# Router bookkeeping: the per-expert token marks move from GpSimd to the Vector engine, with the running count left on GpSimd

A Trainium2 kernel in raw Bass, reviewed for correctness before it was run.

## The reference

~~~python
import numpy as np
import jax
import jax.numpy as jnp
def _softmax(x, axis=-1):
    return jax.nn.softmax(x, axis=axis)
def _gelu(x):
    return jax.nn.gelu(x, approximate=True)
def _silu(x):
    return jax.nn.silu(x)
def _sigmoid(x):
    return jax.nn.sigmoid(x)
def _layernorm(x, axis=-1, eps=1e-05):
    m = jnp.mean(x, axis=axis, keepdims=True)
    v = jnp.var(x, axis=axis, keepdims=True)
    return (x - m) / jnp.sqrt(v + eps)
def _scatter_add(tgt, idx, src, axis=0):
    return tgt.at[idx].add(src)
def _segment_sum(src, seg, n):
    return jax.ops.segment_sum(src, seg, n)
kernel_name = 'mk_seq_preln_d1_jaxref_r8_7ce3b1'
def setup_inputs(seed: int=0):
    np.random.seed(seed)
    _w = jnp.asarray
    def _L0_attn_setup():
        import jax, jax.numpy as jnp
        import numpy as np
        B, T, D, H = (4, 256, 128, 16)
        HEAD_DIM = D // H
        LOCAL_WINDOW = 64
        def _rotate_half(t):
            t1, t2 = jnp.split(t, 2, axis=-1)
            return jnp.concatenate([-t2, t1], axis=-1)
        def _apply_rope(q, k):
            Tq, d = (q.shape[2], q.shape[3])
            half = d // 2
            theta = 1.0 / 10000.0 ** (jnp.arange(half, dtype=jnp.float32) / half)
            pos = jnp.arange(Tq, dtype=jnp.float32)
            freqs = pos[:, None] * theta[None, :]
            freqs = jnp.concatenate([freqs, freqs], axis=-1)
            cos = jnp.cos(freqs)[None, None]
            sin = jnp.sin(freqs)[None, None]
            q = q * cos + _rotate_half(q) * sin
            k = k * cos + _rotate_half(k) * sin
            return (q, k)
        key = jax.random.key(seed)
        k1, k2, k3 = jax.random.split(key, 3)
        x = jax.random.normal(k1, (B, T, D), dtype=jnp.float32)
        Wqkv = jax.random.normal(k2, (D, 3 * D), dtype=jnp.float32) * 0.02
        Wout = jax.random.normal(k3, (D, D), dtype=jnp.float32) * 0.02
        return {'x': x, 'Wqkv': Wqkv, 'Wout': Wout}
    _L0_attn_in = _L0_attn_setup()
    def _L0_ffn_setup():
        import jax, jax.numpy as jnp
        import numpy as np
        B, S, D = (2, 256, 128)
        E, G, K = (32, 8, 4)
        H, SH = (256, 256)
        CAP_FACTOR = 1.25
        def _l2norm(v):
            n = jnp.linalg.norm(v, axis=-1, keepdims=True)
            return v / jnp.maximum(n, 1e-12)
        key = jax.random.key(seed)
        ks = jax.random.split(key, 10)
        x = jax.random.normal(ks[0], (B, S, D), jnp.float32)
        group_centroids = jax.random.normal(ks[1], (G, D), jnp.float32) * 0.02
        expert_centroids = jax.random.normal(ks[2], (E, D), jnp.float32) * 0.02
        bias = jnp.zeros((E,), jnp.float32)
        sd_in = 1.0 / np.sqrt(D).astype(np.float32)
        sd_h = 1.0 / np.sqrt(H).astype(np.float32)
        wg = jax.random.normal(ks[3], (E, D, H), jnp.float32) * sd_in
        wu = jax.random.normal(ks[4], (E, D, H), jnp.float32) * sd_in
        wd = jax.random.normal(ks[5], (E, H, D), jnp.float32) * sd_h
        sg = jax.random.normal(ks[6], (D, SH), jnp.float32) * sd_in
        su = jax.random.normal(ks[7], (D, SH), jnp.float32) * sd_in
        sd_w = jax.random.normal(ks[8], (SH, D), jnp.float32) * sd_h
        return dict(x=x, group_centroids=group_centroids, expert_centroids=expert_centroids, bias=bias, wg=wg, wu=wu, wd=wd, sg=sg, su=su, sd=sd_w)
    _L0_ffn_in = _L0_ffn_setup()
    _d = {'L0_attn_x': _L0_attn_in['x'], 'L0_attn_Wqkv': _L0_attn_in['Wqkv'], 'L0_attn_Wout': _L0_attn_in['Wout'], 'L0_ffn_group_centroids': _L0_ffn_in['group_centroids'], 'L0_ffn_expert_centroids': _L0_ffn_in['expert_centroids'], 'L0_ffn_bias': _L0_ffn_in['bias'], 'L0_ffn_wg': _L0_ffn_in['wg'], 'L0_ffn_wu': _L0_ffn_in['wu'], 'L0_ffn_wd': _L0_ffn_in['wd'], 'L0_ffn_sg': _L0_ffn_in['sg'], 'L0_ffn_su': _L0_ffn_in['su'], 'L0_ffn_sd': _L0_ffn_in['sd']}
    _x0 = _d['L0_attn_x']
    _d['L0_attn_x'] = jax.random.normal(jax.random.fold_in(jax.random.key(seed), 1), (4, 1024, 128), dtype=_x0.dtype)
    del _x0
    return _d
def reference(L0_attn_x, L0_attn_Wqkv, L0_attn_Wout, L0_ffn_group_centroids, L0_ffn_expert_centroids, L0_ffn_bias, L0_ffn_wg, L0_ffn_wu, L0_ffn_wd, L0_ffn_sg, L0_ffn_su, L0_ffn_sd):
    def _L0_attn_ref(x, Wqkv, Wout):
        import jax, jax.numpy as jnp
        import numpy as np
        B, T, D, H = (4, 256, 128, 16)
        HEAD_DIM = D // H
        LOCAL_WINDOW = 64
        def _rotate_half(t):
            t1, t2 = jnp.split(t, 2, axis=-1)
            return jnp.concatenate([-t2, t1], axis=-1)
        def _apply_rope(q, k):
            Tq, d = (q.shape[2], q.shape[3])
            half = d // 2
            theta = 1.0 / 10000.0 ** (jnp.arange(half, dtype=jnp.float32) / half)
            pos = jnp.arange(Tq, dtype=jnp.float32)
            freqs = pos[:, None] * theta[None, :]
            freqs = jnp.concatenate([freqs, freqs], axis=-1)
            cos = jnp.cos(freqs)[None, None]
            sin = jnp.sin(freqs)[None, None]
            q = q * cos + _rotate_half(q) * sin
            k = k * cos + _rotate_half(k) * sin
            return (q, k)
        Bx, Tx, C = x.shape
        h, d, w = (H, HEAD_DIM, LOCAL_WINDOW)
        qkv = x @ Wqkv
        q, k, v = jnp.split(qkv, 3, axis=-1)
        q = q.reshape(Bx, Tx, h, d).transpose(0, 2, 1, 3)
        k = k.reshape(Bx, Tx, h, d).transpose(0, 2, 1, 3)
        v = v.reshape(Bx, Tx, h, d).transpose(0, 2, 1, 3)
        q, k = _apply_rope(q, k)
        idx = jnp.arange(Tx)
        dist = idx[None, :] - idx[:, None]
        allowed = (dist <= 0) & (dist >= -(w - 1))
        scores = jnp.einsum('bhqd,bhkd->bhqk', q, k) / jnp.sqrt(jnp.float32(d))
        scores = jnp.where(allowed[None, None], scores, -jnp.inf)
        weights = jax.nn.softmax(scores, axis=-1)
        out = jnp.einsum('bhqk,bhkd->bhqd', weights, v)
        out = out.transpose(0, 2, 1, 3).reshape(Bx, Tx, C)
        return out @ Wout
    def _L0_ffn_ref(x, group_centroids, expert_centroids, bias, wg, wu, wd, sg, su, sd):
        import jax, jax.numpy as jnp
        import numpy as np
        B, S, D = (2, 256, 128)
        E, G, K = (32, 8, 4)
        H, SH = (256, 256)
        CAP_FACTOR = 1.25
        def _l2norm(v):
            n = jnp.linalg.norm(v, axis=-1, keepdims=True)
            return v / jnp.maximum(n, 1e-12)
        b, s, d = x.shape
        xf = x.reshape(-1, d)
        N = xf.shape[0]
        shared = jax.nn.silu(xf @ sg) * (xf @ su) @ sd
        xn = _l2norm(xf)
        group_scores = xn @ _l2norm(group_centroids).T
        n_top_groups = max(1, G // 2)
        _, top_group_idx = jax.lax.top_k(group_scores, n_top_groups)
        expert_scores = xn @ _l2norm(expert_centroids).T + bias
        expert_to_group = jnp.arange(E) // (E // G)
        sel = jnp.zeros((N, G), xf.dtype).at[jnp.arange(N)[:, None], top_group_idx].set(1.0)
        group_mask = sel[:, expert_to_group]
        masked = expert_scores * group_mask + (1.0 - group_mask) * -1000000000.0
        top_scores, top_idx = jax.lax.top_k(masked, K)
        gates = jax.nn.softmax(top_scores, axis=-1)
        capacity = max(1, int(N / E * K * CAP_FACTOR))
        flat_e = top_idx.reshape(-1)
        flat_g = gates.reshape(-1)
        tok = jnp.repeat(jnp.arange(N), K)
        onehot = jax.nn.one_hot(flat_e, E, dtype=jnp.int32)
        pos = jnp.cumsum(onehot, axis=0)[jnp.arange(N * K), flat_e] - 1
        keep = pos < capacity
        e_s = jnp.where(keep, flat_e, E)
        p_s = jnp.where(keep, pos, 0)
        buf = jnp.zeros((E + 1, capacity, d), xf.dtype).at[e_s, p_s].set(xf[tok])[:E]
        h = jax.nn.silu(jnp.einsum('ecd,edh->ech', buf, wg)) * jnp.einsum('ecd,edh->ech', buf, wu)
        out_e = jnp.einsum('ech,ehd->ecd', h, wd)
        gathered = out_e[flat_e, jnp.minimum(pos, capacity - 1)]
        contrib = gathered * (flat_g * keep.astype(xf.dtype))[:, None]
        routed = jnp.zeros_like(xf).at[tok].add(contrib)
        return (shared + routed).reshape(b, s, d)
    x = L0_attn_x
    x = x + _L0_attn_ref(_layernorm(x, axis=-1), L0_attn_Wqkv, L0_attn_Wout)
    x = x + _L0_ffn_ref(_layernorm(x, axis=-1), L0_ffn_group_centroids, L0_ffn_expert_centroids, L0_ffn_bias, L0_ffn_wg, L0_ffn_wu, L0_ffn_wd, L0_ffn_sg, L0_ffn_su, L0_ffn_sd)
    return x
_drawn_inputs = setup_inputs
def setup_inputs(seed=0):
    import zlib
    import numpy as np
    out = dict(_drawn_inputs(seed))
    spreads = {'L0_ffn_bias': (0.0, 0.1)}
    factors = {}
    for name, (base, spread) in spreads.items():
        noise = np.random.default_rng([zlib.crc32(name.encode()), seed]).standard_normal(out[name].shape)
        drawn = base * np.exp(spread * noise) if base else spread * noise
        out[name] = jnp.asarray(drawn.astype(out[name].dtype))
    for name, factor in factors.items():
        out[name] = (out[name] * factor).astype(out[name].dtype)
    return out
~~~

## The kernel before

This version passed the check below.

Parts that the change does not touch are left out, as marked.

~~~python
from collections import namedtuple
from contextlib import ExitStack
import concourse.bass as bass
from concourse import mybir
F32 = mybir.dt.float32
F32R = mybir.dt.float32r
BF16 = mybir.dt.bfloat16
U32 = mybir.dt.uint32
ALU = mybir.AluOpType
ACT = mybir.ActivationFunctionType
AX = mybir.AxisListType
P = 128
H, DH, WIN = 16, 8, 64
HALF = DH // 2
STRIP = 64
NS = P // STRIP
NG = H // NS
NPART = 6
Q_SLOTS = ((0, 1, 3), (3, 1, 2), (5, 1, 1))
K_SLOTS = ((1, 2, 3), (0, 4, 2), (2, 1, 1))
PEN_ROW = NPART * DH
PW = 2 * P
NX = 4
NU = PW // P * H // 4
NEG = -1e30
NE, NGR, TOPG, TOPK = 32, 8, 4, 4
EPG = NE // NGR
FF = 256
EPS = 1e-5
# ... lines 30 to 32 left out
def constants(N, T):
# ... lines 34 to 40 left out
    kb = np.arange(P)[None, :]
    head_rows = np.zeros((P, NG), np.float32)
    for s in range(NS):
        for part in range(2):
            head_rows[STRIP * s + part * NG:STRIP * s + (part + 1) * NG] = np.eye(NG)
    fields = {
# ... lines 47 to 50 left out
        "head_rows": head_rows,
        "zero": np.zeros((P, 1)),
        "pen": np.where(p % STRIP == PEN_ROW, NEG, 0.0)[:, None],
        "numbers": np.tile(np.arange(NE), (P, 1)),
        "first": np.tile(np.arange(NE) * (cap // P), (P, 1)),
        "limit": np.tile((np.arange(NE) + 1) * cap, (P, 1)),
# ... lines 57 to 65 left out
def block_kernel(nc, x, w_qkv, w_out, group_c, expert_c, bias, w_g, w_u, w_d, s_g, s_u, s_d, const, out, where, cap):
    BT, T, D = x.shape
    N = BT * T
    NT = N // P
    NP = N // PW
    NSLOT = NE * cap
    ST = cap // P
    ROW = D + 2
    OOB = float(1 << 20)
    QK_SCALE = float(DH) ** -0.5
    CH = cap // 2
    TAB = where["cos"][0]
    NM = N // 512
    DRAIN = 3
    EARLY = 6
    NR = 16
    CSTEPS = 2
    SUMS = NT // 2
    PE_SUMS = tuple(range(2, SUMS, 3))
    DVE_SUMS = tuple(q for q in range(SUMS) if q not in PE_SUMS)
    GROUPS = ((0, 2), (2, 4), (4, 12), (12, 20), (20, 28), (28, 32))
    def group_of(n):
        return [g for g, (first, last) in enumerate(GROUPS) if first <= 2 * n < last][0]
    NB = 3
    NZERO = 32
    FILL_ROWS = (0, 64, P)
    NFILL = 16
    FIRST_FILLS = 0
    assert FILL_ROWS[1] * ST >= PW
    assert D == P and cap % P == 0 and NT % 2 == 0 and H * DH == D and T % PW == 0 and T // PW == NX
    x_v = x.rearrange("b (t p) d -> p (b t) d", p=P)
    out_v = out.rearrange("b (t p) d -> p (b t) d", p=P)
    slots_d = nc.dram_tensor("expert_slots", [NSLOT, ROW], F32, kind="Internal").ap()
    pairs_d = nc.dram_tensor("pair_results", [N * TOPK, D], F32, kind="Internal").ap()
    q_d = nc.dram_tensor("rotated_queries", [NP, NPART, DH, NS, NG * PW], BF16, kind="Internal").ap()
    k_d = nc.dram_tensor("rotated_keys", [NP, NPART, DH, NS, NG * (WIN + PW)], BF16, kind="Internal").ap()
    slots_v = slots_d.rearrange("(e p j) c -> e p (j c)", p=P, j=ST)
    pairs_v = pairs_d.rearrange("(p t k) d -> t p (k d)", p=P, k=TOPK)
    with ExitStack() as ctx:
        def sb(name, shape, dt=F32, stack=None):
            return (stack or ctx).enter_context(nc.sbuf_tensor(name, shape, dt))
        def sem(name):
            return ctx.enter_context(nc.semaphore(name))
        bank_pairs = [ctx.enter_context(nc.psum_tensor(f"banks{i}", [P, 2, 512], F32)) for i in range(4)]
# ... lines 110 to 136 left out
        mhalf = sb("mhalf", [P, 8])
        powers = sb("powers", [P, 3, 2])
        st1 = sb("st1", [P, NT, 6])
        st2 = sb("st2", [P, 2, 6])
        mv1 = sb("mv1", [P, NT, 2])
        mv2 = sb("mv2", [P, 2, 2, 2])
        ve1 = sb("ve1", [P, NT])
        pn = sb("pn", [P, NT])
        off1 = sb("off1", [P, NT])
        pin = sb("pin", [P, 3, 2])
        pout = sb("pout", [P, 2, 3, 2])
        off2 = sb("off2", [P, 2])
        unit = sb("unit", [P, 2])
        xn = sb("xn", [P, 2, D])
        ta = sb("ta", [P, 2, PW])
        tb = sb("tb", [P, 2, PW])
        rr = sb("rr", [P, 2, PW])
        r1 = sb("r1", [P, 2, PW])
        parts = sb("parts", [P, 2, 3, 2, WIN + PW], BF16)
        tabs = sb("tabs", [P, 2, T])
        mx = sb("mx", [P, 2, NS, NG])
        mp = sb("mp", [P, 2, NS, STRIP], BF16)
        pvT = sb("pvT", [P, 2, 512])
        rec = sb("rec", [P, 2, H])
        on = sb("on", [P, 2, D])
        oT = sb("oT", [P, PW])
        xfe = sb("xfe", [P, NB, 2, TOPK, ROW])
        sc = sb("sc", [P, 2, NGR + NE])
        es = sb("es", [P, 2, NE])
        es2 = sb("es2", [P, 2, NE])
        gm8 = sb("gm8", [P, 2, 8])
        gi8 = sb("gi8", [P, 2, 8], U32)
        geq = sb("geq", [P, 2, NGR, TOPG])
        gsel = sb("gsel", [P, 2, NGR])
        gpen = sb("gpen", [P, 2, NGR])
        em8 = sb("em8", [P, 2, 8])
        ei8 = sb("ei8", [P, 2, 8], U32)
        ed4 = sb("ed4", [P, 2, TOPK])
        ex4 = sb("ex4", [P, 2, TOPK])
        exs = sb("exs", [P, 2])
        exr = sb("exr", [P, 2])
        oh = sb("oh", [P, 2, TOPK, NE])
        oh2 = sb("oh2", [P, 2, 2, NE])
        sum2 = sb("sum2", [P, NE])
        marks = sb("marks", [P, 2, 3, NE], BF16)
        over = sb("over", [P, 2, NE])
        place = sb("place", [P, 2, NE])
        ohp = sb("ohp", [P, 2, TOPK, NE])
        sidx = sb("sidx", [P, NB, 2, TOPK], U32)
        sgw = sb("sgw", [P, FF])
        suw = sb("suw", [P, FF])
        sdw = sb("sdw", [P, 2, D])
        wgu = sb("wgu", [P, 2, 2, FF])
        wdn = sb("wdn", [P, 2, 2, D])
        zero = sb("zero", [P, TOPK * D])
        xg = sb("xg", [P, 2, ST, ROW])
        ypair = sb("ypair", [P, 2, ST, 2])
        yidx = sb("yidx", [P, 2, ST], U32)
        with ExitStack() as attention_only:
            qS = sb("qS", [P, NX, NG, PW], BF16, attention_only)
            kS = sb("kS", [P, NX, NG, WIN + PW], BF16, attention_only)
            pt = sb("pt", [P, NU, 512], F32, attention_only)
            vals = sb("vals", [P, 2, 2, 2, H, 32], F32, attention_only)
        wgu_parts = sb("wgu_parts", [P, 2, 2, 2, FF], F32R)
        xgT_parts = sb("xgT_parts", [P, 2, 2, cap], F32R)
        hact = sb("hact", [P, 2, 2, cap])
        sact = sb("sact", [P, 2, 2, 512])
        yout = sb("yout", [P, 2, ST, D])
        rload = sb("rload", [P, NR, TOPK, D])
        results = [rload[:, 2 * c:2 * c + 2] for c in range(NR // 2)]
        names = """const_loaded tab_loaded x_first x_next x_loaded wqkv_loaded attn_w_loaded w_loaded cent_loaded fill_done zero_done
        zeroed cent_sum cent_len cent_unit centT_done centT_evac casts pick_cast fills swapped strip_fill strip_pen key_lead
        st1_done mv1_done ve1_ready n_pow off1_ready xn_ready xnT_done xnT_evac proj_done rope_c rope_s rope_sum split_hi split_rest split_mid split_lo
        qk_written v_done v_evac v_prev vals_zero p1_scores p1_reduced negm mT_done mT_evac
        p2_scores exp_done pv_done pv_evac pvT_done recip onorm oT_done oT_evac wout_done x1_ready ln2 powers_set w_pow off2_ready unit_ready xf_ready xf_copied
        xfT_done xfT_evac router_done sc_ready route gate_exp gate_done marks_added sel_ready acc_ready pos_done
        pos_read slots slot_ready sh_gu sh_act sh_mul sh_down sh_added
        xgT_done xgT_hi xgT_lo wgu_hi wgu_lo gu_done h_act h_mul down_done y_evac ypair_ready yidx_ready half_sum comb_step sum_done sum_out stored""".split()
        S = namedtuple("Semaphores", names)(*[sem(n) for n in names])
        strips = [sem(f"strips{b}") for b in range(NX)]
        filled = [sem(f"filled{b}") for b in range(len(FILL_ROWS) - 1)]
        dispatched = [sem(f"dispatched{b}") for b in range(NB)]
        wgu_arrived = [sem(f"wgu_arrived{b}") for b in range(2)]
        wdn_arrived = [sem(f"wdn_arrived{b}") for b in range(2)]
        xg_arrived = [sem(f"xg_arrived{b}") for b in range(2)]
        y_sent = [sem(f"y_sent{b}") for b in range(2)]
        r_arrived = [sem(f"r_arrived{b}") for b in range(NR // 2)]
        def wait(eng, s, value):
            if not (isinstance(value, int) and value < 1):
                eng.wait_ge(s, value)
        def hold(eng):
# ... lines 228 to 231 left out
        def lagged_steps(eng, step, count, ahead):
            FIRST = 3
            LAST = FIRST + (count - 1 - FIRST) // 2 * 2
# ... lines 235 to 237 left out
            for n in range(-1 if ahead else 0, FIRST):
                straight(n)
            with eng.Fori(0, (LAST - FIRST) // 2) as i:
                for c in range(2):
                    step(*[tile_of(i + (FIRST + c - k) // 2, (FIRST + c - k) % 2) for k in lags])
# ... lines 243 to 246 left out
        def _(sp):
# ... lines 248 to 272 left out
            def write_part(m, a):
                for w, (to, (first, step, count), lead) in enumerate(((q_d, Q_SLOTS[a], WIN), (k_d, K_SLOTS[a], 0))):
                    if w and a == 0:
                        sp.wait_ge(S.key_lead, m + 1)
                    rows = to[m, first:first + step * (count - 1) + 1:step].rearrange("n d s (g t) -> (d s g) n t", g=NG)
# ... lines 278 to 337 left out
            reload(2, 0)
            with sp.Fori(0, (NE - 4) // 2) as i:
                for k in (3, 4):
                    reload(2 * i + k, k % 2)
# ... lines 342 to 363 left out
        def _(pool):
            g = nc.gpsimd
            g.memset(mhalf[:, :], -0.5).then_inc(S.cent_len, 1)
            g.memset(powers[:, 0], -0.5).then_inc(S.powers_set, 1)
            g.memset(powers[:, 1], 0.5).then_inc(S.powers_set, 1)
            g.memset(powers[:, 2], -0.5).then_inc(S.powers_set, 1)
            g.memset(xg[:, :, :, 0:D], 0.0).then_inc(S.fill_done, 1)
            g.memset(xg[:, :, :, D:D + 1], OOB).then_inc(S.fill_done, 1)
            g.memset(xg[:, :, :, D + 1:ROW], 0.0).then_inc(S.fill_done, 1)
            g.memset(qS[:, :, :, :].rearrange("p x g t -> p (x g t)").bitcast(F32), 1.0019378662109375).then_inc(S.strip_fill, 1)
            def first_power(group):
                first, last = GROUPS[group]
                pool.wait_ge(S.ve1_ready, group + 1)
                pool.wait_ge(S.cent_len, 1)
                g.tensor_tensor(pn[:, first:last], ve1[:, first:last], mhalf[:, 0:last - first], ALU.pow).then_inc(S.n_pow, 1)
            first_power(0)
            first_power(1)
            pool.wait_ge(S.cent_sum, 1)
            g.tensor_scalar(cent_n[:, 1:2], cent_n[:, 0:1], 1e-24, None, ALU.max).then_inc(S.cent_len, 1)
            pool.wait_ge(S.cent_len, 2)
            g.tensor_tensor(cent_n[:, 2:3], cent_n[:, 1:2], mhalf[0:NGR + NE, 0:1], ALU.pow).then_inc(S.cent_len, 1)
            g.memset(kS[:, :, :, :].rearrange("p x g t -> p (x g t)").bitcast(F32), 0.0).then_inc(S.strip_fill, 1)
            def step(n, f, p, s, w, r, z):
                y = z - 1 if z is not None and 0 < z and z - 1 + 4 < NP else None
                def dispatch(m, j, k):
                    g.indirect_dma_start(
                        out=slots_d, out_offset=bass.IndirectOffsetOnAxis(ap=sidx[:, m % NB, j, k:k + 1], axis=0),
                        in_=xfe[:, m % NB, j, k, :], in_offset=None, bounds_check=NSLOT - 1,
                        oob_is_err=False).then_inc(dispatched[m % NB], 16)
                def paced(maxima_done):
                    if p is not None:
                        pool.wait_ge(S.p1_reduced, NU * p + maxima_done)
                        hold(pool)
                if f is not None and f < 3:
                    first_power(f + 2)
                if f == 0:
                    g.memset(zero[:, :], 0.0).then_inc(S.zero_done, 1)
                    g.memset(xT_all[:, 0:WIN], 0.0).then_inc(S.fills, 1)
                    g.memset(mp[:, :, :, :], 0.0).then_inc(S.fills, 1)
                    g.memset(vals[:, :, :, :, :, :].rearrange("p x j b h c -> p (x j b h c)"), 0.0).then_inc(S.vals_zero, 1)
                    pool.wait_ge(S.vals_zero, 1)
                    g.memset(vals[:, :, :, :, :, DH:DH + 1], 1.0).then_inc(S.fills, 1)
                if f == 2:
                    first_power(5)
                def marked():
                    pool.wait_ge(S.route, 16 * r + 16)
                    wait(pool, S.pos_done, r)
                    if r == 0:
                        pool.wait_ge(S.casts, 6)
                    g.tensor_tensor(oh2[:, :, :, :], oh[:, :, 0:2], oh[:, :, 2:TOPK], ALU.add).then_inc(S.marks_added, 1)
                    pool.wait_ge(S.marks_added, 2 * r + 1)
                    m = marks[:, r % 2]
                    g.tensor_tensor(m[:, 1:3], oh2[:, :, 0], oh2[:, :, 1], ALU.add).then_inc(S.sel_ready, 1)
                    pool.wait_ge(S.sel_ready, r + 1)
                    wait(pool, S.acc_ready, r)
                    g.tensor_tensor(sum2[:, :], m[:, 1], m[:, 2], ALU.add).then_inc(S.marks_added, 1)
                    pool.wait_ge(S.marks_added, 2 * r + 2)
                    g.tensor_tensor(marks[:, 1 - r % 2, 0], m[:, 0], sum2[:, :], ALU.add).then_inc(S.acc_ready, 1)
                def ready(m):
                    if m < len(FILL_ROWS) - 1:
                        pool.wait_ge(filled[m], 16 * NFILL)
                    pool.wait_ge(S.xf_copied, m + 1)
                    pool.wait_ge(S.xf_ready, 2 * m + 2)
                    pool.wait_ge(S.gate_done, 2 * m + 2)
                    pool.wait_ge(S.slot_ready, m + 1)
                    hold(pool)
                def behind(signal, value):
                    pool.wait_ge(signal, value)
                    hold(pool)
                def lengths_raised():
                    pool.wait_ge(S.ln2, 6 * w + 6)
                    if w == 0:
                        pool.wait_ge(S.powers_set, 3)
                    wait(pool, S.xf_ready, 2 * (w - 1))
                    wait(pool, S.unit_ready, w - 1)
                    g.tensor_tensor(pout[:, w % 2], pin[:, :, :], powers[:, :, :], ALU.pow).then_inc(S.w_pow, 1)
                if p is None and z is not None:
                    if y is not None:
                        dispatch(y, 1, 0)
                        dispatch(y, 1, 1)
                        behind(S.exp_done, NU * s + 2)
                        dispatch(y, 1, 2)
                        dispatch(y, 1, 3)
                    ready(z)
                    dispatch(z, 0, 0)
                    if s is not None:
                        behind(S.exp_done, NU * s + 4)
                    elif w is not None:
                        behind(S.oT_evac, w + 1)
                    dispatch(z, 0, 1)
                    if w is not None:
                        behind(S.x1_ready, w + 1)
                    dispatch(z, 0, 2)
                    if w is not None:
                        lengths_raised()
                    elif r is not None:
                        behind(S.sc_ready, r + 1)
                    dispatch(z, 0, 3)
                    if s is not None:
                        behind(S.exp_done, NU * s + 6)
                    dispatch(z, 1, 0)
                    if s is not None:
                        behind(S.exp_done, NU * s + 8)
                    dispatch(z, 1, 1)
                    if r is not None:
                        marked()
                    for k in range(2, TOPK):
                        dispatch(z, 1, k)
                    return
                if y is not None:
                    behind(S.slot_ready, z + 1)
                    dispatch(y, 1, 0)
                    paced(4)
                    dispatch(y, 1, 1)
                    if f is not None:
                        behind(S.rope_sum, f + 1)
                    elif s is not None:
                        behind(S.exp_done, NU * s + 4)
                    dispatch(y, 1, 2)
                    paced(6)
                    dispatch(y, 1, 3)
                if z is not None:
                    ready(z)
                    if w is not None:
                        behind(S.x1_ready, w + 1)
                    dispatch(z, 0, 0)
                    if f is not None:
                        behind(S.split_mid, f + 1)
                    else:
                        behind(S.exp_done, NU * s + 6)
                    dispatch(z, 0, 1)
                if w is not None:
                    lengths_raised()
                if z is not None:
                    dispatch(z, 0, 2)
                if r is not None:
                    marked()
                if z is not None:
                    dispatch(z, 0, 3)
            attention_steps(step)
            pool.wait_ge(S.zeroed, 16 * NZERO)
            def scatter(e, c, more):
                pool.wait_ge(S.yidx_ready, e + 1)
                for j in range(ST):
                    if j == 3 and more:
                        pool.wait_ge(S.h_mul, 4 * e + 8)
                    pool.wait_ge(S.y_evac, ST * e + (j + 1))
                    hold(pool)
                    g.indirect_dma_start(
                        out=pairs_d, out_offset=bass.IndirectOffsetOnAxis(ap=yidx[:, c, j:j + 1], axis=0),
                        in_=yout[:, c, j, :], in_offset=None, bounds_check=N * TOPK - 1,
                        oob_is_err=False).then_inc(y_sent[c], 16)
            with pool.Fori(0, NE // 2 - 1) as i:
                for c in range(2):
                    scatter(2 * i + c, c, True)
            scatter(NE - 2, 0, True)
            scatter(NE - 1, 1, False)
        @block.scalar
        def _(act):
            a = nc.scalar
            act.dma_start(wqkv[:, :], w_qkv).then_inc(S.wqkv_loaded, 16)
            act.dma_start(cent[0:NGR, :], group_c).then_inc(S.cent_loaded, 16)
            act.dma_start(cent[NGR:NGR + NE, :], expert_c).then_inc(S.cent_loaded, 16)
            act.dma_start(wout[:, :], w_out).then_inc(S.attn_w_loaded, 16)
            act.dma_start(bias_b[:, :], bias.rearrange("(o e) -> o e", o=1).broadcast_to([P, NE]))\
               .then_inc(S.attn_w_loaded, 16)
            def shared_silu(m, halves=(0, 1)):
                for h in halves:
                    act.wait_ge(S.sh_gu, 4 * m + (2 * h + 1))
                    wait(act, S.sh_down, m - 1)
                    a.activation(sact[:, m % 2, h], bank[h][:, :], ACT.Silu).then_inc(S.sh_act, 1)
            def step(n, f, p, s, w, r, z):
                def exponentials(j, c):
                    if s is not None:
                        wait(act, S.pv_done, 2 * (s - 1) + (j + 1))
                        for st in range(NS):
                            u = 4 * j + NS * c + st
                            act.wait_ge(S.p2_scores, NU * s + (u + 1))
                            a.activation(pt[:, u], bank[2 + st][:, :], ACT.Exp, scale=QK_SCALE).then_inc(S.exp_done, 1)
# ... lines 543 to 557 left out
                values_out(w, 1)
                if f is not None and f not in (1, 2):
                    norm_out(f)
                if n is not None:
# ... lines 562 to 577 left out
                if z is not None:
                    act.wait_ge(S.route, 16 * z + 15)
                    wait(act, S.gate_done, 2 * z)
                    for j in range(2):
# ... lines 582 to 622 left out
                values_out(s, 0)
                if r is not None and w != NP - 1:
                    turned_out()
                if w == NP - 1:
# ... lines 627 to 694 left out
        def _(pe):
# ... lines 696 to 698 left out
            def shared_gate_up(m, halves=(0, 1)):
                if m == 0 and 0 in halves:
                    pe.wait_ge(S.w_loaded, 16 * 3)
                    pe.wait_ge(S.p1_reduced, NU * NP)
# ... lines 703 to 723 left out
            def step(n, f, p, s, w, r, z):
# ... lines 725 to 751 left out
                def second_scores(j, c):
# ... lines 753 to 770 left out
                    for i in range(4):
                        for hb in range(2):
                            for st in range(NS):
                                rows = slice(STRIP * st, STRIP * (st + 1))
                                at = j * P + hb * WIN
                                last = mm(bank[2 + st][:, i * P + hb * WIN:i * P + (hb + 1) * WIN],
                                          kS[rows, s % NX, 4 * c + i, at:at + P],
                                          qS[rows, s % NX, 4 * c + i, at:at + WIN], start=False,
                                          stop=(i == 3 and hb == 1), skip_group_check=True)
                                if i == 3 and hb == 1:
                                    last.then_inc(S.p2_scores, 1)
                def weighted_values(m, j, c):
# ... lines 783 to 837 left out
                def routed():
# ... lines 839 to 843 left out
                    last.then_inc(S.router_done, 1)
                if f is not None and s is None:
                    norm_turned()
                    projection_swapped()
# ... lines 848 to 850 left out
                if w is not None:
                    weighted_values(w, 1, 1)
                if f is not None and s is not None:
                    norm_turned()
                if s is not None:
# ... lines 856 to 865 left out
                if z is not None:
                    pe.wait_ge(S.sel_ready, z + 1)
                    wait(pe, S.acc_ready, z)
                    pe.wait_ge(S.v_evac, 3 * min(z + 4, NP))
                    both = bank[4][:, 0:2 * NE].rearrange("p (j e) -> p j e", j=2)
                    m = marks[:, z % 2]
                    mm(both, before_b[:, :], m[:, 1:3], start=True, stop=False, skip_group_check=True)
                    mm(both, ones_b[:, :], m[:, 0:1].broadcast_to([P, 2, NE]), start=False, stop=False,
                       skip_group_check=True)
                    mm(both[:, 1], ones_b[:, :], m[:, 1], start=False, stop=True, skip_group_check=True)\
                      .then_inc(S.pos_done, 1)
                if w == NP - 1:
                    tokens_turned()
                    shared_gate_up(0, (0,))
                    routed()
                if r == NP - 1:
                    shared_down(0)
                    shared_gate_up(1, (1,))
                if f is not None and s is not None:
                    projection_swapped()
                if p is not None:
                    first_scores(0, 1)
                if f is not None and s is not None:
                    projection()
                if s is not None:
# ... lines 891 to 930 left out
                if p is not None:
                    first_scores(1, 1)
                if r is not None and w != NP - 1:
                    routed()
                if r == NP - 1:
# ... lines 936 to 1015 left out
        def _(dve):
# ... lines 1017 to 1025 left out
            def variances(group):
                first, last = GROUPS[group]
                dve.wait_ge(S.mv1_done, last)
                var = mv1[:, first:last, 1]
                v.scalar_tensor_tensor(ve1[:, first:last], var, EPS, var, ALU.add, ALU.max).then_inc(S.ve1_ready, 1)
            def offsets(group):
                first, last = GROUPS[group]
# ... lines 1033 to 1051 left out
            for copy in (v.tensor_copy(ident_b[:, :], ident),
                         v.tensor_copy(before_b[:, :], field("before")),
                         v.tensor_copy(maskq_b[:, :], field("maskq")),
                         v.tensor_copy(eye2_b[:, :], field("eye2")),
                         v.tensor_copy(marks[:, 0, 0], field("first"))):
                copy.then_inc(S.casts, 1)
            offsets(1)
# ... lines 1059 to 1063 left out
            def shared_add(m):
                dve.wait_ge(S.sh_down, m + 1)
                xs = x_all[:, 4 * m:4 * m + 4, :]
                v.tensor_tensor(xs, xs, bank[6 + m % 2][:, :].rearrange("p (t d) -> p t d", d=D), ALU.add)\
                 .then_inc(S.sh_added, 1)
            def step(n, f, p, s, w, r, z):
# ... lines 1070 to 1072 left out
                def maxima(j, c):
                    dve.wait_ge(S.p1_scores, NU * p + 4 * j + NS * (c + 1))
                    v.tensor_reduce(mx[:, j, :, 4 * c:4 * c + 4], bank_pairs[0][:, :, :].rearrange("p s (c j) -> p s c j", c=4),
                                    AX.X, ALU.max).then_inc(S.p1_reduced, NS)
                top = mx[:, :, :, :].rearrange("p j s g -> p (j s) g")
                minus_part = lambda part: mp[:, :, :, part * NG:(part + 1) * NG].rearrange("p j s g -> p (j s) g")
# ... lines 1079 to 1087 left out
                def rotate():
# ... lines 1089 to 1098 left out
                    for q, (t, bk, done) in ((1, (tb, bank[5], S.rope_s)), (0, (ta, bank[4], S.rope_c))):
                        dve.wait_ge(S.proj_done, 2 * f + 2 - q)
                        v.tensor_tensor(t[:, :, :], bk[:, :].rearrange("p (c t) -> p c t", c=2),
                                        tabs[:, q:q + 1, at:at + PW].broadcast_to([P, 2, PW]), ALU.mult).then_inc(done, 1)
                        if group and q:
                            begin = group[0] + (5 if f == 0 else 0)
                            statistics(begin, begin + 2)
                    dve.wait_ge(S.rope_c, f + 1)
                    dve.wait_ge(S.rope_s, f + 1)
                    wait(dve, S.split_hi, f)
                    v.tensor_tensor(rr[:, :, :], ta[:, :, :], tb[:, :, :], ALU.add).then_inc(S.rope_sum, 1)
                    if f == 0:
                        statistics(group[0] + 7, group[1])
# ... lines 1112 to 1132 left out
                def add_attention():
                    dve.wait_ge(S.wout_done, w + 1)
                    xs = x_all[:, 2 * w:2 * w + 2, :]
                    v.tensor_tensor(xs, xs, bank[7][:, PW:2 * PW].rearrange("p (j d) -> p j d", j=2), ALU.add)\
                     .then_inc(S.x1_ready, 1)
                def second_stats():
# ... lines 1139 to 1146 left out
                def lengths():
                    var = mv2[:, w % 2, :, 1]
                    dve.wait_ge(S.ln2, 6 * w + 4)
                    wait(dve, S.w_pow, w)
                    v.tensor_scalar(pin[:, 0:2], var.unsqueeze(1).broadcast_to([P, 2, 2]), EPS, None, ALU.add).then_inc(S.ln2, 1)
                    v.tensor_scalar(pin[:, 2], var, float(D), 1e-24 * EPS, ALU.mult, ALU.max).then_inc(S.ln2, 1)
                def second_norm():
# ... lines 1154 to 1158 left out
                def scores():
# ... lines 1160 to 1166 left out
                        dve.wait_ge(S.attn_w_loaded, 16 * 2)
                    v.tensor_tensor(es[:, :, :], sc[:, :, NGR:NGR + NE],
                                    bias_b[:, :].unsqueeze(1).broadcast_to([P, 2, NE]), ALU.add).then_inc(S.route, 1)
                def groups():
                    for j in range(2):
                        hold(dve)
                        v.max(gm8[:, j], sc[:, j, 0:NGR]).then_inc(S.route, 1)
                    for j in range(2):
                        dve.wait_ge(S.route, 16 * r + 2 + j)
                        hold(dve)
                        v.max_index(gi8[:, j], gm8[:, j], sc[:, j, 0:NGR]).then_inc(S.route, 1)
                    dve.wait_ge(S.route, 16 * r + 5)
                    v.tensor_tensor(geq[:, :, :, :],
                                    numbers[:, 0:NGR].unsqueeze(1).unsqueeze(3).broadcast_to([P, 2, NGR, TOPG]),
                                    gi8[:, :, 0:TOPG].unsqueeze(2).broadcast_to([P, 2, NGR, TOPG]), ALU.is_equal)\
                     .then_inc(S.route, 1)
                    dve.wait_ge(S.route, 16 * r + 6)
                    v.tensor_reduce(gsel[:, :, :], geq[:, :, :, :], AX.X, ALU.add).then_inc(S.route, 1)
                def masked():
                    dve.wait_ge(S.route, 16 * r + 7)
                    v.tensor_scalar(gpen[:, :, :], gsel[:, :, :], 1e9, -1e9, ALU.mult, ALU.add).then_inc(S.route, 1)
                    v.tensor_tensor(by_group(es2[:, :, :]), by_group(es[:, :, :]),
                                    gsel[:, :, :].unsqueeze(3).broadcast_to([P, 2, NGR, EPG]), ALU.mult)\
                     .then_inc(S.route, 1)
                    dve.wait_ge(S.route, 16 * r + 9)
                    v.tensor_tensor(by_group(es[:, :, :]), by_group(es2[:, :, :]),
                                    gpen[:, :, :].unsqueeze(3).broadcast_to([P, 2, NGR, EPG]), ALU.add)\
                     .then_inc(S.route, 1)
                def experts():
                    dve.wait_ge(S.route, 16 * r + 10)
                    for j in range(2):
                        hold(dve)
                        v.max(em8[:, j], es[:, j]).then_inc(S.route, 1)
                    for j in range(2):
                        dve.wait_ge(S.route, 16 * r + 11 + j)
                        hold(dve)
                        v.max_index(ei8[:, j], em8[:, j], es[:, j]).then_inc(S.route, 1)
                    wait(dve, S.gate_exp, 2 * r)
                    v.tensor_tensor(ed4[:, :, :], em8[:, :, 0:TOPK], em8[:, :, 0:1].broadcast_to([P, 2, TOPK]),
                                    ALU.subtract).then_inc(S.route, 1)
                def mark():
                    dve.wait_ge(S.route, 16 * r + 14)
                    wait(dve, S.acc_ready, r)
                    v.tensor_tensor(oh[:, :, :, :], numbers.unsqueeze(1).unsqueeze(1).broadcast_to([P, 2, TOPK, NE]),
                                    ei8[:, :, 0:TOPK].unsqueeze(3).broadcast_to([P, 2, TOPK, NE]), ALU.is_equal)\
                     .then_inc(S.route, 1)
                def places():
                    dve.wait_ge(S.pos_done, z + 1)
                    both = bank[4][:, 0:2 * NE].rearrange("p (j e) -> p j e", j=2)
                    v.tensor_tensor(over[:, :, :], both, field("limit").unsqueeze(1).broadcast_to([P, 2, NE]), ALU.is_ge)\
                     .then_inc(S.slots, 1)
                    dve.wait_ge(S.slots, 2 * z + 1)
                    v.scalar_tensor_tensor(place[:, :, :], over[:, :, :], OOB, both, ALU.mult, ALU.add)\
                     .then_inc(S.pos_read, 1)
                def chosen():
                    dve.wait_ge(S.pos_read, z + 1)
                    v.tensor_tensor(ohp[:, :, :, :], oh[:, :, :, :],
                                    place[:, :, :].unsqueeze(2).broadcast_to([P, 2, TOPK, NE]), ALU.mult).then_inc(S.slots, 1)
                    dve.wait_ge(S.slots, 2 * z + 2)
                    wait(dve, dispatched[z % NB], 16 * 2 * TOPK * (z // NB))
                    with nc.allow_low_precision("one whole number and zeros"):
                        v.tensor_reduce(sidx[:, z % NB], ohp[:, :, :, :], AX.X, ALU.add).then_inc(S.slot_ready, 1)
                def gates():
                    dve.wait_ge(S.gate_exp, 2 * z + 2)
                    v.reciprocal(exr[:, :], exs[:, :]).then_inc(S.gate_done, 1)
                    dve.wait_ge(S.gate_done, 2 * z + 1)
                    v.tensor_tensor(xfe[:, z % NB, :, :, D + 1], ex4[:, :, :],
                                    exr[:, :].unsqueeze(2).broadcast_to([P, 2, TOPK]), ALU.mult).then_inc(S.gate_done, 1)
                def at(m, operation, *args):
                    if m is not None:
                        operation(*args)
                filling = f == 0 or f == 1
                if filling:
                    rotate()
                    rest()
                    low()
                if f == 0:
                    offsets(2)
                if f == 1:
                    variances(3)
                at(p, maxima, 0, 0)
                if f == 2:
                    offsets(3)
                    statistics(GROUPS[4][0], GROUPS[4][0] + 3)
                at(r, second_norm)
                at(z, places)
                at(z, chosen)
                at(w, normalise)
                at(p, maxima, 0, 1)
# ... lines 1256 to 1303 left out
            def combine(i, q):
# ... lines 1305 to 1308 left out
                two = results[c]
                v.tensor_tensor(two[:, :, 0:2], two[:, :, 0:2], two[:, :, 2:TOPK], ALU.add).then_inc(S.half_sum, 1)
                xp = x_all[:, 2 * q:2 * q + 2, :]
                for k in range(2):
                    dve.wait_ge(S.half_sum, i + 1)
                    if k:
                        dve.wait_ge(S.comb_step, CSTEPS * i + 1)
                    v.tensor_tensor(xp, xp, two[:, :, k], ALU.add).then_inc(S.comb_step, 1)
            def expert_step(en, e, ed):
                def times_up(ch):
# ... lines 1319 to 1359 left out
_INS = ["L0_attn_x", "L0_attn_Wqkv", "L0_attn_Wout", "L0_ffn_group_centroids", "L0_ffn_expert_centroids",
        "L0_ffn_bias", "L0_ffn_wg", "L0_ffn_wu", "L0_ffn_wd", "L0_ffn_sg", "L0_ffn_su", "L0_ffn_sd"]
def kernel(**inputs):
# ... lines 1363 to 1368 left out
    for name in _INS:
        a = _np.ascontiguousarray(inputs[name])
        arrays[f"in_{name}_dram"] = a
        args.append(nc.dram_tensor(f"in_{name}_dram", a.shape, _mybir.dt.from_np(a.dtype), kind="ExternalInput").ap())
# ... lines 1373 to 1375 left out
    args.append(nc.dram_tensor("constants_dram", const.shape, _mybir.dt.float32, kind="ExternalInput").ap())
    args.append(nc.dram_tensor("out_0_dram", shape, _mybir.dt.float32, kind="ExternalOutput").ap())
# ... lines 1378 to 1381 left out
~~~

## The change

For each pair of token tiles the kernel marks which experts every token chose, so that prefix matmuls can give each choice its slot. The marks were built on GpSimd by two adds through `oh2`. They now come from one VectorE `tensor_reduce` of the one-hot tensor `oh` over the four choices, written straight to bf16 `marks`. GpSimd keeps only the sum of the two tiles and the running count, which shortens the path to the position matmuls and frees `oh2`.

~~~diff
--- before.py
+++ after.py
@@ -175,9 +175,8 @@
         ex4 = sb("ex4", [P, 2, TOPK])
         exs = sb("exs", [P, 2])
         exr = sb("exr", [P, 2])
         oh = sb("oh", [P, 2, TOPK, NE])
-        oh2 = sb("oh2", [P, 2, 2, NE])
         sum2 = sb("sum2", [P, NE])
         marks = sb("marks", [P, 2, 3, NE], BF16)
         over = sb("over", [P, 2, NE])
         place = sb("place", [P, 2, NE])
@@ -404,21 +403,17 @@
                     pool.wait_ge(S.vals_zero, 1)
                     g.memset(vals[:, :, :, :, :, DH:DH + 1], 1.0).then_inc(S.fills, 1)
                 if f == 2:
                     first_power(5)
-                def marked():
-                    pool.wait_ge(S.route, 16 * r + 16)
-                    wait(pool, S.pos_done, r)
+                def counted():
+                    pool.wait_ge(S.sel_ready, r + 1)
                     if r == 0:
                         pool.wait_ge(S.casts, 6)
-                    g.tensor_tensor(oh2[:, :, :, :], oh[:, :, 0:2], oh[:, :, 2:TOPK], ALU.add).then_inc(S.marks_added, 1)
-                    pool.wait_ge(S.marks_added, 2 * r + 1)
                     m = marks[:, r % 2]
-                    g.tensor_tensor(m[:, 1:3], oh2[:, :, 0], oh2[:, :, 1], ALU.add).then_inc(S.sel_ready, 1)
-                    pool.wait_ge(S.sel_ready, r + 1)
+                    g.tensor_tensor(sum2[:, :], m[:, 1], m[:, 2], ALU.add).then_inc(S.marks_added, 1)
+                    pool.wait_ge(S.marks_added, r + 1)
                     wait(pool, S.acc_ready, r)
-                    g.tensor_tensor(sum2[:, :], m[:, 1], m[:, 2], ALU.add).then_inc(S.marks_added, 1)
-                    pool.wait_ge(S.marks_added, 2 * r + 2)
+                    wait(pool, S.pos_done, r)
                     g.tensor_tensor(marks[:, 1 - r % 2, 0], m[:, 0], sum2[:, :], ALU.add).then_inc(S.acc_ready, 1)
                 def ready(m):
                     if m < len(FILL_ROWS) - 1:
                         pool.wait_ge(filled[m], 16 * NFILL)
@@ -465,9 +460,9 @@
                     if s is not None:
                         behind(S.exp_done, NU * s + 8)
                     dispatch(z, 1, 1)
                     if r is not None:
-                        marked()
+                        counted()
                     for k in range(2, TOPK):
                         dispatch(z, 1, k)
                     return
                 if y is not None:
@@ -496,9 +491,9 @@
                     lengths_raised()
                 if z is not None:
                     dispatch(z, 0, 2)
                 if r is not None:
-                    marked()
+                    counted()
                 if z is not None:
                     dispatch(z, 0, 3)
             attention_steps(step)
             pool.wait_ge(S.zeroed, 16 * NZERO)
@@ -1205,12 +1200,17 @@
                     v.tensor_tensor(ed4[:, :, :], em8[:, :, 0:TOPK], em8[:, :, 0:1].broadcast_to([P, 2, TOPK]),
                                     ALU.subtract).then_inc(S.route, 1)
                 def mark():
                     dve.wait_ge(S.route, 16 * r + 14)
-                    wait(dve, S.acc_ready, r)
                     v.tensor_tensor(oh[:, :, :, :], numbers.unsqueeze(1).unsqueeze(1).broadcast_to([P, 2, TOPK, NE]),
                                     ei8[:, :, 0:TOPK].unsqueeze(3).broadcast_to([P, 2, TOPK, NE]), ALU.is_equal)\
                      .then_inc(S.route, 1)
+                    dve.wait_ge(S.route, 16 * r + 16)
+                    wait(dve, S.pos_done, r - 1)
+                    wait(dve, S.acc_ready, r - 1)
+                    with nc.allow_low_precision("zeros and ones"):
+                        v.tensor_reduce(marks[:, r % 2, 1:3], oh[:, :, :, :].rearrange("p j k e -> p j e k"), AX.X,
+                                        ALU.add).then_inc(S.sel_ready, 1)
                 def places():
                     dve.wait_ge(S.pos_done, z + 1)
                     both = bank[4][:, 0:2 * NE].rearrange("p (j e) -> p j e", j=2)
                     v.tensor_tensor(over[:, :, :], both, field("limit").unsqueeze(1).broadcast_to([P, 2, NE]), ALU.is_ge)\
~~~

## The check

The check is the build for the chip, then a run in the instruction-level simulator with its race detector on. The run must end, and the outputs must be finite and agree with the reference within bounds. The ways it can end:

A. it passes
B. a data race: two accesses to the same memory (SBUF, PSUM or DRAM) that nothing orders, a PSUM bank conflict among them
C. a semaphore race: a wait that different increments can meet, or an increment or clear that is not ordered with a wait and can change what the wait sees
D. deadlock or hang: instructions wait on each other for ever, whether the build finds the cycle, the simulator stops, or the run times out
E. NaN or inf turns up in an output or on the way
F. wrong values: finite, but they differ from the reference by more than the check allows
G. a read of memory that was never written or still holds another tile's data, or an access out of bounds
H. the build refuses the kernel: no space, an operand or instruction that the hardware rules do not allow, or a check of the builder such as low-precision accumulation
I. the chip stops the program with an error

## The review, before the run

Riskiest first. The attention steps are taken as a pipeline in which `z` trails `r` by one step.

**`sum2` (GpSimd writes, GpSimd reads).** The old code had `wait(pool, S.acc_ready, r)` ahead of the `sum2` write. Now `sum2` for trip r is written after only `pool.wait_ge(S.sel_ready, r + 1)`, and `acc_ready` is awaited afterwards. The previous reader is GpSimd's own add of trip r-1, which raises `acc_ready` to r.

`sel_ready` r+1 comes from a VectorE reduce that knows only `acc_ready` r-1. The PE contributes `pos_done` r, which itself needs only `acc_ready` r-1. `w_pow` does not close the gap either. So this write-after-read rests on GpSimd program order alone.

Both instructions cover the same partitions, so each Q7 core meets them in order and the silicon is safe. The read of r-1 also lies a whole step earlier. The open point is whether the race detector accepts same-engine order for a write after a read. The kernel does guard a same-engine write after write with `vals_zero`, so this place deserves the least trust.

**`marks[:, r % 2, 1:3]` (VectorE writes; PE and GpSimd read).** The last users of this half were trip r-2.
- The PE's reads end at `pos_done` r-1, and GpSimd's `sum2` read ends before `acc_ready` r-1. Both are awaited: `wait(dve, S.pos_done, r - 1)` and `wait(dve, S.acc_ready, r - 1)`.
- For r = 0 and 1 the values are -1 and 0, and `wait` skips them; there is no earlier user.
- New readers wait for `sel_ready` r+1 (GpSimd) or z+1 (PE). There is one increment per trip from one engine.

**`marks[:, 1 - r % 2, 0]` (GpSimd writes).** The PE's read for z = r-1 is closed by `wait(pool, S.pos_done, r)`. GpSimd's own read of trip r-1 is closed by `acc_ready` r. Row 0 and rows 1:3 are disjoint bytes. The initial row comes from a VectorE cast, which GpSimd awaits with `casts` 6.

**`oh` (now only VectorE).** `route` counts 1 for scores, 5 after the group indices, 10 after masking, 14 after the expert indices, 15 for `ed4` and 16 for `oh`. So `dve.wait_ge(S.route, 16 * r + 16)` covers the read after write. Overwriting at r+1 follows `places`, which waits for `pos_done` r+1, and that implies `sel_ready` r+1. `chosen` reads `oh` before that and its product is awaited through `slots`. Dropping `acc_ready` r there is sound because GpSimd no longer reads `oh`.

**Orderings once carried through GpSimd.** `sel_ready` formerly implied GpSimd's wait on `slot_ready`. The `ohp` rewrite is still behind the `sidx` reduce: the marks reduce comes later on VectorE, and its `sel_ready` passes through the PE back as `pos_done`. At z = 0 the PE's use of the cast constants was also behind GpSimd's `casts` wait; the visible casts precede the marks reduce on VectorE.

**`marks_added`.** It now rises once per trip, and the wait is r+1. No other visible use remains.

**Deadlock.** VectorE's new waits are on the previous step's PE matmul and an earlier GpSimd trip. The PE now needs less of GpSimd than before. No cycle.

**Shapes and build.** `oh` is [P, 2, 4, 32]; `p j k e -> p j e k` reduced over X gives [P, 2, 32], equal to `marks[:, r % 2, 1:3]`. That is three free dimensions, like the existing `sidx` reduce. The bf16 output is inside `nc.allow_low_precision`. Removing `oh2` frees 512 bytes per partition and keeps the relative layout of later tensors.

**Numerics.** Each reduce sums four zeros or ones with distinct experts, so the result is exact in bf16. The running count uses the same values as before.

Chances: A 0.63, B 0.27, C 0.02, D 0.02, E 0.005, F 0.02, G 0.005, H 0.025, I 0.005.

Forecast: A

## The result

The version failed with a data race.

~~~text
RaceCondition: Single-core race (core 0)
WRITE(sum2) without proper synchronization with prior op READ(sum2) which is Pool instruction #31, but this WRITE is only synchronized with Pool instructions through #30.
Prior Instruction I-544 :  PL TensorTensor wait:S[marks_added]>=1 out=[dt.bfloat16@marks_set+96:[[192, 128], [1, 32]]] in=[dt.bfloat16@marks_set:[[192, 128], [1, 32]], dt.float32@sum2_set:[[32, 128], [1, 32]]] op=AluOpType.add  update:S[acc_ready]++1
Current Instruction I-569 :  PL TensorTensor wait:S[sel_ready]>=2 out=[dt.float32@sum2_set:[[32, 128], [1, 32]]] in=[dt.bfloat16@marks_set+128:[[192, 128], [1, 32]], dt.bfloat16@marks_set+160:[[192, 128], [1, 32]]] op=AluOpType.add  update:S[marks_added]++1
~~~

## The repair

A later version passed the same check. Against the failing version:

~~~diff
--- before.py
+++ after.py
@@ -402,22 +402,22 @@
                     g.memset(vals[:, :, :, :, :, :].rearrange("p x j b h c -> p (x j b h c)"), 0.0).then_inc(S.vals_zero, 1)
                     pool.wait_ge(S.vals_zero, 1)
                     g.memset(vals[:, :, :, :, :, DH:DH + 1], 1.0).then_inc(S.fills, 1)
                 if f == 2:
                     first_power(5)
                 def counted():
                     pool.wait_ge(S.sel_ready, r + 1)
                     if r == 0:
                         pool.wait_ge(S.casts, 6)
+                    wait(pool, S.acc_ready, r)
                     m = marks[:, r % 2]
                     g.tensor_tensor(sum2[:, :], m[:, 1], m[:, 2], ALU.add).then_inc(S.marks_added, 1)
                     pool.wait_ge(S.marks_added, r + 1)
-                    wait(pool, S.acc_ready, r)
                     wait(pool, S.pos_done, r)
                     g.tensor_tensor(marks[:, 1 - r % 2, 0], m[:, 0], sum2[:, :], ALU.add).then_inc(S.acc_ready, 1)
                 def ready(m):
                     if m < len(FILL_ROWS) - 1:
                         pool.wait_ge(filled[m], 16 * NFILL)
                     pool.wait_ge(S.xf_copied, m + 1)
                     pool.wait_ge(S.xf_ready, 2 * m + 2)
                     pool.wait_ge(S.gate_done, 2 * m + 2)
                     pool.wait_ge(S.slot_ready, m + 1)
~~~

## Which parts matter

Each of these was run through the same check:

- only the part of the repair at lines 411 to 411 (from `m = marks[:, r % 2]`) of the failing version: passed the check
- only the part of the repair at lines 414 to 414 (from `wait(pool, S.acc_ready, r)`) of the failing version: failed with a data race, as before

## Why

The race is on `sum2`, which only GpSimd writes and reads. In `counted()` trip r writes it with `g.tensor_tensor(sum2[:, :], m[:, 1], m[:, 2], ALU.add)`. The last instruction of the same trip, the add into `marks[:, 1 - r % 2, 0]`, reads it and raises `acc_ready`. The write of trip r must therefore come after the read of trip r-1, that is, after `acc_ready` reaches r.

The tool message fits this for r = 1:

- The prior instruction waits `S[marks_added]>=1` and writes `marks_set+96`. With three rows of 32 elements in each half, that is `marks[:, 1, 0]`, the closing add of trip 0.
- The current instruction waits `S[sel_ready]>=2` and reads `marks_set+128` and `+160`, which are `marks[:, 1, 1]` and `marks[:, 1, 2]`. It is the `sum2` write of trip 1.
- The detector finds that write ordered after Pool instructions only through #30, while the reader is #31.

Three places were candidates for supplying the order:

- **GpSimd itself.** In the failing version `wait(pool, S.acc_ready, r)` stands after the `sum2` write, so it orders only the closing add.
- **`sel_ready`.** The reduce that raises it to r+1 waits `wait(dve, S.acc_ready, r - 1)`, one trip too old for `sum2`. At r = 1 the value is 0, and `wait` emits nothing for a value below 1.
- **The PE.** Its matmuls for z wait `wait(pe, S.acc_ready, z)`. With z one step behind r, that is again `acc_ready` r-1. At z = 0 this wait too is skipped.

None of these reaches `acc_ready` 1 before the write of trip 1. The detector does not take program order on GpSimd as ordering a write after an earlier read.

The version before the change had the order through `acc_ready` twice. `marked()` placed `wait(pool, S.acc_ready, r)` directly before the `sum2` write. VectorE also waited `wait(dve, S.acc_ready, r)` before raising `route` to 16r+16, which GpSimd awaited. The change moved the first wait past the write, replaced the second by a wait for r-1, and took the two marks adds off GpSimd, whose awaited increments (`marks_added` 2r+1 and `sel_ready` r+1) came after the closing add of trip r-1 and so had given the order too.

The repair inserts `wait(pool, S.acc_ready, r)` before the `sum2` write. `acc_ready` reaches r only when the closing add of trip r-1 has completed, so the write now follows that read. The run with this insertion alone passed.

Removing the later `wait(pool, S.acc_ready, r)` has nothing to do with the fault. That part alone failed with the same race, and beside the insertion the later wait is redundant. The insertion supplies the missing order rather than hiding the access from the checker.

The relaxed VectorE wait on `acc_ready` r-1 stayed in the passing version. It was sufficient for GpSimd's reads of the `marks` rows it guards; unlike the old wait for r, it does not cover `sum2`. The evidence does not show whether the unsynchronised pair could give a wrong number on a chip.

## On a chip

Probably only the checker objects: the Trainium skill's GPSIMD Engine Reference says that each Q7 core starts its share of the next instruction when it has finished its share of the last, and its warning about consecutive Pool instructions is of reads of partitions that another core wrote, whereas here both instructions cover the same 128 partitions core by core. This rests on that page and the access patterns in the message; no run on a chip is shown.

## The review in hindsight

The review found the exact place and called it the one deserving the least trust, but it chose A and gave B 0.27. Its trace was right: "So this write-after-read rests on GpSimd program order alone."

What went wrong was the weighing that came next. The review argued, with nothing in the result against it, that "the silicon is safe" and left as "The open point" whether the detector accepts same-engine order for a write after a read. The check is the simulator with its race detector, so safety on silicon could not settle that point, and the review itself had noted that `vals_zero` guards a same-engine write after write.

The removed lines spoke to it as well. In `marked()` the `acc_ready` wait stood directly before the `sum2` write, and that write needs `acc_ready` r for nothing except the earlier read of `sum2`. The passing version thus ordered this very pair by semaphore, although the wait also served the closing add's read of `marks` row 0, so its place was a hint rather than proof. Having found no semaphore path left for it, the review had grounds to forecast B.

## What to carry to other kernels

When a wait is moved later, list every access between its old and new places and find, for each that relied on it, another wait or an explicit drain that gives the same order. Relaxing a wait on another engine by one trip can remove a second, indirect copy of the same order. Here the race detector refused a scratch buffer that one GpSimd instruction reads and a later one overwrites, because no semaphore path led from the reader's completion to the overwrite, even though both are on one engine and in program order; check for such a path.
